# A change to a kernel

A Trainium2 kernel in raw Bass. Each change is traced through the code before it is run; then its result is given, and at the end why.

## The inputs

From the reference program:

~~~python
kernel_name = 'mk_conv_preact_d2_conv_nchw512_6231d8'
~~~

The reference program's inputs, by name, type and shape:

~~~text
x: float32 [16, 512, 32, 32]
L0_conv_q_w: float32 [512, 512]
L0_conv_kv_w: float32 [1024, 512]
L0_conv_dw_w: float32 [512, 1, 3, 3]
L0_conv_dw_b: float32 [512]
L0_conv_bn_gamma: float32 [512]
L0_conv_bn_beta: float32 [512]
L0_conv_bn_mean: float32 [512]
L0_conv_bn_var: float32 [512]
L0_conv_pw_w: float32 [512, 512, 1, 1]
L0_conv_pw_b: float32 [512]
L0_conv_proj_w: float32 [512, 512]
L0_conv_proj_b: float32 [512]
L0_conv_enh1_w: float32 [512, 512]
L0_conv_enh1_b: float32 [512]
L0_conv_enh2_w: float32 [512, 512]
L0_conv_enh2_b: float32 [512]
L1_conv_bias: float32 [512]
L1_conv_up_filter: float32 [12]
L1_conv_down_filter: float32 [12]
~~~

## The kernel

This version passes the check below. Parts that the changes do not touch are left out, as marked.

~~~python
from contextlib import ExitStack
import concourse.bass as bass
from concourse import mybir
F32 = mybir.dt.float32
F32R = mybir.dt.float32r
I32 = mybir.dt.int32
U32 = mybir.dt.uint32
ALU = mybir.AluOpType
ACT = mybir.ActivationFunctionType
AX = mybir.AxisListType
P = 128
B, C, H, W = 16, 512, 32, 32
N = H * W
CT = C // P
NT = N // P
HALF = 512
HEADS, POOL = 8, 7
AG = POOL * POOL
PAIR = 2 * AG
AGS = HEADS * AG
HD = C // HEADS
SCALE = float(HD) ** -0.5
GROUP = C // 32
GN_EPS, BN_EPS = 1e-5, 1e-5
SLOPE, CLAMP, ROOT2 = 0.2, 256.0, 2.0 ** 0.5
# ... lines 26 to 28 left out
MR, MC = 4, 8
PHASES = (2 * H + TAPS - 2) // 2
WH, WW = MR + 5, MC + 5
WIN_N = WH * WW
PT_N = 4 * MR * MC
ROWS, COLS = range(0, PHASES, MR), range(0, PHASES, MC)
PADH = 5 + ROWS[-1] + MR
SPANS = [(max(0, n - 5), max(0, 5 - n), min(W, n + MC) - max(0, n - 5)) for n in COLS]
PATCHES = [(m, n) for m in ROWS for n in COLS]
# ... lines 38 to 45 stand in the diff
NORM_PARTS = 6
COLS_AT = {ROWS_AT + POOL: (0, 1, 2), ROWS_AT + POOL + 1: (3, 4), ROWS_AT + POOL + 2: (5, 6)}
POOL_XT = (3, 5, 7)
# ... lines 49 to 54 left out
Z_AT = {ITEMS * pair + SECTION_PATCHES[z][-1] // 2 + 2: (pair, z) for pair in range(2) for z in range(3)}
Z_LAST = (1, 2)
def z_bank(pair, z, c):
    return 2 * ((3 * pair + z) % 2) + c
def down_part(p):
# ... lines 60 to 62 left out
    return (z, slice(k_lo - first, k_hi - first), slice(l_lo, l_hi),
            slice(k_lo - k0, k_hi - k0), slice(l_lo - l0, l_hi - l0))
def build(nc, x, wq, wk, wvT, pwT, projT, proj, w1T, w2T, dw_w, dw_b, bn_g, bn_b, bn_m, bn_v, pw_b,
          proj_b, enh1_b, enh2_b, bias, up_f, down_f, out, agent_dram, filt_dram):
    with ExitStack() as ctx:
        def sb(name, shape, dt=F32):
            return ctx.enter_context(nc.sbuf_tensor(name, shape, dt))
        def overlay(name, shape):
            with nc.sbuf_tensor(name, shape, F32) as full:
                pass
            return full, sb(name + "_r", shape, F32R)
        def sem(name):
            return ctx.enter_context(nc.semaphore(name))
        w_q, w_k, w_vT, w_projT, w_p1 = [sb(n, [P, CT, C]) for n in ("w_q", "w_k", "w_vT", "w_projT", "w_p1")]
# ... lines 77 to 83 stand in the diff
        par = sb("par", [P, 8, CT])
        tapb = sb("tapb", [P, CT])
        b1p = sb("b1p", [P, CT])
        area = sb("area", [P, POOL, POOL])
        xin = sb("xin", [P, CT, N])
        xn, xn_r = overlay("xn", [P, CT, N])
        x2, x2_r = overlay("x2", [P, CT, N])
        reg_m, reg_m_r = overlay("reg_m", [P, HEADS // 2, C])
# ... lines 92 to 97 left out
        mix_out = prep[0:AG, MIX:MIX + C]
        mix_in = prep[:, MIX + C:MIX + C + CT * AG].rearrange("p (t i j) -> p t i j", i=POOL, j=POOL)
        pwo = prep[:, AGS + 3 * CT * AG:AGS + 4 * CT * AG].rearrange("p (t a) -> p t a", a=AG)
        xwin, reg_f = overlay("xwin", [P, RING, C])
        f_hi = reg_f[0:PAIR]
        reg_a, reg_a_r = overlay("reg_a", [P, NT * C + NT * AGS + 3 * CT * AGS])
        def part(start, *shape, of=reg_a):
            n = 1
            for k in shape:
                n *= k
            names = "abcd"[:len(shape)]
            return of[:, start:start + n].rearrange(f"p ({' '.join(names)}) -> p {' '.join(names)}",
                                                       **dict(zip(names, shape)))
        xT, pT = part(0, NT, C), part(NT * C, NT, AGS)
        pxT = part(NT * (C + AGS), CT, AGS)
        g_k_hi, g_q_hi = [part(NT * (C + AGS) + k * CT * AGS, CT, AGS, of=reg_a_r) for k in (1, 2)]
        g_k_lo = reg_m_r[:].rearrange("p t c -> p (t c)")[:, AGS:AGS + CT * AGS].rearrange("p (t a) -> p t a", t=CT)
        x_ring = [reg_f[:, 0:2], reg_f[:, 2:4], part(NT * (C + AGS), 2, C, of=reg_a_r)]
        BAND_N = PADH * WW
        XPAD = CT * len(COLS) * BAND_N
        xpad_run = part(0, CT, len(COLS), BAND_N)
        xpad = part(0, CT, len(COLS), BAND_N).rearrange("p t n (h w) -> p t n h w", w=WW)
        LOW = 2 * len(COLS) * BAND_N
        f_lo = part(LOW, CT, C, of=reg_a_r)[0:PAIR]
        m_lo = part(LOW + CT * C, CT, C, of=reg_a_r)[0:PAIR]
# ... lines 123 to 128 stand in the diff
        qT_hi = reg_y_r[:, CT * N:2 * CT * N].rearrange("p (n t s) -> p n t s", n=NT, t=4)
        qT_lo = x2_r[:].rearrange("p c (h t s) -> p (c h) t s", h=2, t=4)
        kmax_run, ksum_run = reg_y[:, 0:AGS], reg_y[:, AGS:2 * AGS]
        qp = reg_y[:, 2 * AGS:6 * AGS].rearrange("p (s a) -> p s a", s=4)
        g_q_lo = reg_y_r[:, 6 * AGS:(6 + CT) * AGS].rearrange("p (t a) -> p t a", t=CT)
        YPT = RING * HALF
        rowsum = reg_y[:, YPT:YPT + CT * POOL * W].rearrange("p (t i w) -> p t i w", t=CT, i=POOL)
        CPAD = YPT + CT * POOL * W
# ... lines 137 to 142 stand in the diff
        at_in = reg_y[0:PAIR, ATI:ATI + CT * P].rearrange("p (t d) -> p t d", t=HEADS // 2)
        kmax = sb("kmax", [PAIR, HEADS // 2])
        ones = sb("ones", [P, 1])
        krec = sb("krec", [PAIR, HEADS // 2])
        qmax, qsum = sb("qmax", [P, 2, HEADS]), sb("qsum", [P, 2, HEADS])
        bns = sb("bns", [P, CT, 2, 6])
        stat = sb("stat", [P, CT, 2])
        gs = sb("gs", [P, CT, 2])
        small = sb("small", [P, 8, CT])
        nv, ny, nt1, nt2 = [small[:, k, :] for k in range(4)]
        rstd, shift = [small[:, 4 + k, :] for k in range(2)], [small[:, 6 + k, :] for k in range(2)]
        idle = [sb(f"idle{j}", [P, 8]) for j in range(2)]
        carried = [0, 0]
        fzero = x2[0:2, 1, HALF:HALF + FILT]
        frow = [x2[0:WIN_N, 2, 2 * MR * j:2 * MR * j + 2 * MR] for j in range(2)]
        fcol = [x2[0:WIN_N, 3, 2 * MC * j:2 * MC * j + 2 * MC] for j in range(2)]
        psum = ctx.enter_context(nc.psum_tensor("psum", [P, 8, HALF], F32))
# ... lines 160 to 166 left out
        v_op, v_tap, v_p1, v_b1, v_dn, v_bias = [sem(n) for n in ("v_op", "v_tap", "v_p1", "v_b1", "v_dn", "v_bias")]
# ... lines 168 to 177 left out
        pw_ready, pwo_ready = sem("pw_ready"), sem("pwo_ready")
        at_stored, at_loaded, at_turned, at_ready = sem("at_stored"), sem("at_loaded"), sem("at_turned"), sem("at_ready")
# ... lines 180 to 185 stand in the diff
        sk_made, sT_ready, kmax_run_ready = sem("sk_made"), sem("sT_ready"), sem("kmax_run_ready")
        kmax_turned, kmax_ready, kmax_spread = sem("kmax_turned"), sem("kmax_ready"), sem("kmax_spread")
# ... lines 188 to 197 left out
        h1_made, h1_ready, o_made, x2_ready = sem("h1_made"), sem("h1_ready"), sem("o_made"), sem("x2_ready")
        border_ready = sem("border_ready")
        xpad_ready = [sem("xpad_ready_act"), sem("xpad_ready_dve")]
        win_made, win_ready = sem("win_made"), sem("win_ready")
        up_made, relu_ready, up_read = sem("up_made"), sem("relu_ready"), sem("up_read")
# ... lines 203 to 210 left out
        def row(v):
            return v.rearrange("(a n) -> a n", a=1)
# ... lines 213 to 224 stand in the diff
            return reg_y_r[:, 6 * AGS + HALF * k:6 * AGS + HALF * k + HALF]
        def pT_ring(n, k):
            if n % 4 < 2:
                return part(NT * (C + AGS) + AGS * (2 * (n % 4) + k), AGS, of=reg_a_r)
            return g_k_lo[:, 2 * (n % 4 - 2) + k, :]
        def xT_low_part(eng, n):
            return eng.tensor_tensor(xT_ring(n, 1), xT[:, n, :], xT_ring(n, 0).bitcast(F32), ALU.subtract)
# ... lines 232 to 234 left out
        def _(sp):
            def load_x(i, first=False):
                for t in range(CT):
                    sp.dma_start(xin[:, t, :], x[i].rearrange("(t p) n -> t p n", p=P)[t])\
                        .then_inc(x_first[t] if first else x_loaded, 16)
            def load_pw():
                sp.dma_start(w_pwT, tiles(pwT)).then_inc(pw_load, 16)
            def mix_bounce(i):
                sp.wait_ge(mix_ready, i + 1)
                sp.dma_start(agent_dram[1].rearrange("(a c) -> a c", a=AG), mix_out).then_inc(mix_stored, 16)
                sp.wait_ge(mix_stored, 16 * i + 16)
                sp.dma_start(mix_in.rearrange("p t i j -> p t (i j)"),
                             agent_dram[1].rearrange("(t p a) -> p t a", t=CT, p=P)).then_inc(mix_loaded, 16)
            def agent_bounce(i, first=False):
                sp.wait_ge(pwo_ready, i + 1)
                sp.dma_start(agent_dram[0].rearrange("(t p a) -> p t a", t=CT, p=P), pwo).then_inc(at_stored, 16)
                sp.wait_ge(at_stored, 16 * i + 16)
                if not first:
                    sp.wait_ge(at_turned, i)
                for hh in range(2):
                    src = agent_dram[0].rearrange("(t h i d) -> h i t d", t=HEADS // 2, h=2, i=AG)[hh]
                    sp.dma_start(at_in[AG * hh:AG * hh + AG, :, HD * hh:HD * hh + HD], src).then_inc(at_loaded, 16)
            def store(b, pair, half):
                sp.wait_ge(z_ready, 12 * b + 6 * pair + (4 if half == 0 else 6))
                for c in range(2):
                    t = 2 * pair + c
                    sp.dma_start(out[b].rearrange("(t p) n -> t p n", p=P)[t, :, HALF * half:HALF * half + HALF],
                                 x2[:, t, HALF * half:HALF * half + HALF]).then_inc(x2_moved, 16)
            load_x(0, first=True)
            sp.wait_ge(pool_setup, 1)
            sp.dma_start(m_bias[0:AG, :], row(proj_b).broadcast_to([AG, C])).then_inc(row_load, 16)
            sp.dma_start(x2[0:AG, 0, 0:C], row(enh2_b).broadcast_to([AG, C])).then_inc(x2_moved, 16)
            sp.dma_start(filt_dram, fzero).then_inc(f_store, 16)
            sp.wait_ge(f_store, 16)
            for j, f in enumerate((up_f, down_f)):
                sp.dma_start(filt_dram[j:j + 1, 16:16 + TAPS], row(f)).then_inc(f_store, 16)
            sp.wait_ge(f_store, 48)
            for j in range(2):
                for dst, start, steps in ((frow[j], 10, [[2, WH], [0, WW], [1, 2 * MR]]),
                                          (fcol[j], 2, [[0, WH], [2, WW], [1, 2 * MC]])):
                    sp.dma_start(dst,
                                 bass.AP(tensor=filt_dram.tensor, offset=FILT * j + start, ap=steps)).then_inc(f_load, 16)
            mix_bounce(0)
# ... lines 278 to 291 stand in the diff
                    mix_bounce(b + 1)
                store(b, 1, 0)
# ... lines 294 to 296 left out
            with sp.Fori(0, B - 1, 1) as b:
                image(b, True)
            image(B - 1, False)
            sp.wait_ge(x2_moved, 16 + 16 * 8 * B)
        @block.gpsimd
        def _(pool):
            links = [0]
            def link(ins, base, carried=True):
                links[0] += 1
                ins.then_inc(pchain, 1)
                pool.wait_ge(pchain, base + links[0])
                if not carried:
                    carry(pool, 0)
            pool.memset(ident[:], 0.0)
# ... lines 311 to 316 stand in the diff
            for i, (r0, r1) in enumerate(WIN):
                for par_j in range(2):
# ... lines 319 to 321 left out
            link(pool.affine_select(out=ident[:], in_=ident[:], compare_op=ALU.not_equal, fill=1.0, base=0,
                                    pattern=[[-1, P]], channel_multiplier=1), 0)
# ... lines 324 to 342 stand in the diff
                    ins = pool.tensor_scalar(pooled[:, t], pooled[:, t], rstd[0][:, t:t + 1],
                                             shift[0][:, t:t + 1], ALU.mult, ALU.add)
                ins.then_inc(pn_ready, 1)
                pool.wait_ge(mix_loaded, 16 * i + 16)
                carry(pool, 0)
                link(pool.memset(cpad, 0.0), base, carried=False)
                for t in range(CT):
                    ins = pool.tensor_copy(cpad[:, t, 1:1 + POOL, 1:1 + POOL], mix_in[:, t])
                link(ins, base)
                pool.wait_ge(v_tap, 1)
                for k in range(9):
                    win = cpad[:, :, k // 3:k // 3 + POOL, k % 3:k % 3 + POOL]
                    tap = tapw[:, :, k:k + 1].rearrange("p t (a b) -> p t a b", a=1).broadcast_to([P, CT, POOL, POOL])
                    if k == 0:
                        link(pool.tensor_tensor(conv, win, tap, ALU.mult), base)
                    else:
                        link(pool.tensor_tensor(ctmp, win, tap, ALU.mult), base)
                        link(pool.tensor_tensor(conv, conv, ctmp, ALU.add), base)
                c3 = conv.rearrange("p t i j -> p t (i j)")
                tb = tapb[:].rearrange("p (t o) -> p t o", o=1).broadcast_to([P, CT, AG])
                link(pool.tensor_tensor(c3, c3, tb, ALU.add), base, carried=False)
                pool.tensor_scalar(c3, c3, 0.0, None, ALU.max).then_inc(conv_ready, 1)
            agent_conv(0, 0)
            assert links[0] == PCHAIN_BEFORE, ("PCHAIN_BEFORE", links[0])
            def image(b, ahead):
                links[0] = 0
                base = PCHAIN_BEFORE + PCHAIN_IMAGE * b
                for n in range(NT):
                    pool.wait_ge(qrec_ready, NT * b + n + 1)
                    e = qp[:, n % 4, :].rearrange("p (h a) -> p h a", h=HEADS)
                    r = qsum[:, n % 2, :].rearrange("p (h o) -> p h o", o=1).broadcast_to([P, HEADS, AG])
                    pool.tensor_tensor(e, e, r, ALU.mult).then_inc(qp_ready, 1)
# ... lines 375 to 390 left out
                carry(pool, 0)
                border(0)
                border(1)
                for i in range(8):
                    nh, f = i // 4, i % 4
                    cs = slice(HALF * nh, HALF * nh + HALF)
                    pool.wait_ge(h1_full, 8 * b + i + 1)
# ... lines 398 to 408 stand in the diff
                image(b, True)
            image(B - 1, False)
        @block.scalar
        def _(act):
            def copy(out_, in_, scale=1.0):
                return act.activation(out_, in_, ACT.Copy, scale=scale)
            def norm_x(i, t):
                act.wait_ge(norm_ready, i + 1)
                act.activation(xn[:, t, :], xin[:, t, :], ACT.Identity, scale=rstd[0][:, t:t + 1],
                               bias=shift[0][:, t:t + 1]).then_inc(xn_ready, 1)
            def turn_agents(i):
                act.wait_ge(at_turned, i + 1)
                copy(at_bd, psum[:, 1, 0:AGS].rearrange("p (t a) -> p t a", a=PAIR), SCALE).then_inc(at_ready, 1)
            def g_copy(i, g):
                act.wait_ge(g_made, 8 * i + g + 1)
                copy((g_k_hi if g < CT else g_q_hi)[:, g % CT, :], psum[:, 4 + g % 4, 0:AGS]).then_inc(g_high, 1)
            def x_split(i, n):
# ... lines 426 to 429 left out
                copy(ring(n, 0), xn[:, :, token_tile(n)]).then_inc(x_high, 1)
# ... lines 431 to 433 left out
            for dst, src, loaded in ((pw_in, proj, p1_load), (p1_in, w1T, p1_load), (w_pwT, pwT, pw_load), (w_k[:], wk, kq_load),
                                     (w_q[:], wq, kq_load), (w_vT[:], wvT, v_load), (w_projT[:], projT, proj_load),
                                     (w2_in, w2T, w2_load)):
                act.dma_start(dst, tiles(src)).then_inc(loaded, 16)
# ... lines 438 to 444 left out
            def image(b, ahead):
                def xT_copy(n):
                    act.wait_ge(xT_made, NT * b + n + 1)
                    copy(xT[:, n, :], psum[:, 4, :]).then_inc(xT_ready[0], 1)
                def sT_copy(n):
                    act.wait_ge(sk_made, NT * b + n + 1)
                    copy(pT[:, n, :], psum[:, n % 2, 0:AGS]).then_inc(sT_ready, 1)
# ... lines 452 to 457 left out
                def xT_split(n):
# ... lines 459 to 463 left out
                    copy(xT_ring(n, 0), xT[:, n, :]).then_inc(xT_high, 1)
                def p_split(n):
                    act.wait_ge(kexp_ready, NT * b + n + 1)
                    copy(pT_ring(n, 0), pT[:, n, :]).then_inc(p_high, 1)
                def px_copy(t):
                    act.wait_ge(px_made, 4 * b + t + 1)
                    copy(pxT[:, t, :], psum[:, PX_BANKS[t], 0:AGS]).then_inc(px_ready, 1)
                def qT_copy(n):
                    act.wait_ge(qT_made, NT * b + n + 1)
                    copy(qT_hi[0:PAIR, n], psum[0:PAIR, 6, :].rearrange("p (t n) -> p t n", t=4))\
# ... lines 474 to 500 left out
                for t in range(4):
                    act.wait_ge(f_made, 4 * b + t + 1)
                    copy(f_hi[:, t, :], psum[0:PAIR, 4 + t, :], krec[:, t:t + 1]).then_inc(f_ready, 1)
                for t in range(1, 4):
                    act.wait_ge(m_made, 4 * b + t + 1)
                    copy(m_hi[:, t, :], psum[0:PAIR, t, :], krec[:, t:t + 1]).then_inc(m_high, 1)
                for i in range(8):
                    nh, f = i // 4, i % 4
                    act.wait_ge(h1_made, 8 * b + i + 1)
                    act.activation(h1_hi[:, f, HALF * nh:HALF * nh + HALF], psum[:, (4 + i) % 8, :], ACT.Relu,
                                   bias=b1p[:, f:f + 1]).then_inc(h1_ready, 1)
                def pad(t, n):
                    c0, at, cn = SPANS[n]
                    act.activation(xpad[:, t, n, 5:5 + H, at:at + cn],
                                   x2[:, t, :].rearrange("p (h w) -> p h w", h=H)[:, :, c0:c0 + cn],
                                   ACT.Identity, scale=rstd[1][:, t:t + 1], bias=shift[1][:, t:t + 1])\
                        .then_inc(xpad_ready[0], 1)
                act.wait_ge(norm1_ready, 2 * b + 1)
                for n in range(len(COLS)):
# ... lines 520 to 526 stand in the diff
                        .then_inc(relu_ready, 1)
                win_copy(0)
                win_copy(1)
                relu(0)
                for s in range(STEPS):
                    if s + 2 < STEPS:
                        win_copy(s + 2)
                    if s + 1 < STEPS:
# ... lines 535 to 554 left out
        def _(dve):
            links = [0]
            def link(ins, base, carried=True):
                links[0] += 1
                ins.then_inc(chain, 1)
                dve.wait_ge(chain, base + links[0])
                if not carried:
                    carry(dve, 1)
            def rsqrt(v, y, base, part=None):
                a, c = nt1[:, 0:v.shape[1]], nt2[:, 0:v.shape[1]]
                if part in (None, 0):
                    link(dve.tensor_scalar(a.bitcast(U32), v.bitcast(U32), 1, None, ALU.logical_shift_right), base)
                    link(dve.tensor_scalar(y.bitcast(I32), a.bitcast(I32), -1.0, float(0x5F3759DF), ALU.mult, ALU.add), base)
                    link(dve.tensor_scalar(v, v, -0.5, None, ALU.mult), base)
                for step in range(1, 4):
                    if part in (None, step):
                        link(dve.tensor_tensor(a, y, v, ALU.mult), base)
                        link(dve.tensor_tensor(c, a, y, ALU.mult), base)
                        link(dve.scalar_tensor_tensor(y, c, 1.5, y, ALU.add, ALU.mult), base)
            def bn_stats(src, t, half):
                return dve.bn_stats(bns[:, t, half, :], src[:, t, HALF * half:HALF * half + HALF])
            def channel_stats(tiles_, base, ready):
                for t in tiles_:
                    ins = dve.bn_aggr(stat[:, t, :], bns[:, t])
                ts = slice(tiles_[0], tiles_[-1] + 1)
                link(ins, base)
                link(dve.tensor_tensor(nt1[:, 0:len(tiles_)], stat[:, ts, 0], stat[:, ts, 0], ALU.mult), base)
                dve.tensor_tensor(stat[:, ts, 1], stat[:, ts, 1], nt1[:, 0:len(tiles_)], ALU.add).then_inc(ready, 1)
            def group_norm(made, i, bank, which, tiles_, base, ready, part=None):
                n = len(tiles_)
                ts = slice(tiles_[0], tiles_[-1] + 1)
                if part in (None, 0):
# ... lines 587 to 592 left out
                if part is None:
                    rsqrt(nv[:, 0:n], rstd[which][:, ts], base)
                elif 1 <= part <= 4:
                    rsqrt(nv[:, 0:n], rstd[which][:, ts], base, part - 1)
                if part in (None, NORM_PARTS - 1):
                    dve.scalar_tensor_tensor(shift[which][:, ts], gs[:, ts, 0], -1.0, rstd[which][:, ts], ALU.mult, ALU.mult)\
                        .then_inc(ready, 1)
            def pool_rows(i_img, i):
                r0, r1 = WIN[i]
                src = xin[:].rearrange("p t (h w) -> p t w h", h=H)[:, :, :, r0:r1]
                return dve.tensor_reduce(rowsum[:, :, i, :], src, AX.X, ALU.add)
# ... lines 604 to 607 left out
            def mix_copy(i, bank):
                dve.wait_ge(mix_made, i + 1)
                dve.tensor_copy(mix_out, psum[0:AG, bank, :]).then_inc(mix_ready, 1)
            def pwo_copy(i, bank, first=False):
# ... lines 612 to 614 left out
                dve.tensor_tensor(pwo, psum[:, bank, 0:CT * AG].rearrange("p (t a) -> p t a", t=CT),
                                  par[:, 5, :].rearrange("p (t o) -> p t o", o=1).broadcast_to([P, CT, AG]), ALU.add)\
                    .then_inc(pwo_ready, 1)
            def x_rest(i, n):
                dve.wait_ge(x_high, NT * i + n + 1)
                dve.tensor_tensor(ring(n, 1), xn[:, :, token_tile(n)], ring(n, 0).bitcast(F32), ALU.subtract)\
                    .then_inc(x_low, 1)
            def g_rest(i, g):
                dve.wait_ge(g_high, 8 * i + g + 1)
                hi, lo = (g_k_hi, g_k_lo) if g < CT else (g_q_hi, g_q_lo)
                dve.tensor_tensor(lo[:, g % CT, :], psum[:, 4 + g % 4, 0:AGS], hi[:, g % CT, :].bitcast(F32), ALU.subtract)\
# ... lines 626 to 643 left out
            link(dve.tensor_tensor(ny, ny, par[:, 1, :], ALU.mult), 0)
            link(dve.tensor_tensor(nt1, par[:, 0, :], par[:, 3, :], ALU.subtract), 0)
            link(dve.tensor_tensor(nt1, nt1, ny, ALU.mult), 0)
            link(dve.tensor_tensor(tapb[:], nt1, par[:, 2, :], ALU.add), 0)
            dve.tensor_tensor(tapw[:], tapw[:], ny.rearrange("p (t o) -> p t o", o=1).broadcast_to([P, CT, 9]),
                              ALU.mult).then_inc(v_tap, 1)
            mix_copy(0, 7)
            for t in range(CT):
                dve.wait_ge(pe_p1, t + 1)
                dve.tensor_copy(w_p1[:, t, :], psum[:, t, :]).then_inc(v_p1, 1)
# ... lines 654 to 665 stand in the diff
            pwo_copy(0, 5, first=True)
            dve.wait_ge(pe_dn, 1)
            dve.tensor_copy(op_dn[:].rearrange("p a b -> p (a b)"), psum[:, 6, 0:WIN_N]).then_inc(v_dn, 1)
            dve.wait_ge(w2_load, 16)
            link(dve.tensor_copy(flat(w_2T_hl[:, 0]), flat(w2_in)), 0)
            dve.tensor_tensor(flat(w_2T_hl[:, 1]), flat(w2_in), flat(w_2T_hl[:, 0]).bitcast(F32), ALU.subtract).then_inc(w_split, 1)
# ... lines 672 to 675 left out
            assert links[0] == CHAIN_BEFORE, ("CHAIN_BEFORE", links[0])
            def image(b, ahead):
                links[0] = 0
                base = CHAIN_BEFORE + CHAIN_IMAGE * b
# ... lines 680 to 690 left out
                def k_sub(n):
                    if n == 0:
                        dve.wait_ge(kmax_spread, b + 1)
                    dve.tensor_tensor(pT[:, n, :], pT[:, n, :], psum[:, 1, 0:AGS], ALU.subtract).then_inc(ksub_ready, 1)
# ... lines 695 to 697 left out
                def q_sub(n):
# ... lines 699 to 701 left out
                    dve.tensor_tensor(qp[:, n % 4, :].rearrange("p (h a) -> p h a", h=HEADS), s,
                                      qmax[:, n % 2, :].rearrange("p (h o) -> p h o", o=1).broadcast_to([P, HEADS, AG]),
                                      ALU.subtract).then_inc(qsub_ready, 1)
# ... lines 705 to 711 left out
                def qT_rest(n):
                    hi, src = qT_hi[0:PAIR, n], psum[0:PAIR, 6 + n % 2, :].rearrange("p (t n) -> p t n", t=4)
                    if n % 2:
                        dve.wait_ge(qT_made, NT * b + n + 1)
                        dve.tensor_copy(hi, src).then_inc(qT_ready[1], 1)
                    dve.wait_ge(qT_ready[n % 2], 4 * b + n // 2 + 1)
                    dve.tensor_tensor(qT_lo[0:PAIR, n], src, hi.bitcast(F32), ALU.subtract).then_inc(qT_low, 1)
# ... lines 719 to 765 left out
                for hh in range(2):
                    r, c = slice(HD * hh, HD * hh + HD), slice(AG * hh, AG * hh + AG)
# ... lines 768 to 772 left out
                def rest(low, high, src, t, ready, n):
                    dve.wait_ge(ready, n)
                    return dve.scalar_tensor_tensor(low[:, t, :], src, krec[:, t:t + 1], high[:, t, :].bitcast(F32),
                                                    ALU.mult, ALU.subtract)
# ... lines 777 to 779 left out
                link(dve.scalar_tensor_tensor(m_tmp, psum[0:PAIR, 0, :], krec[:, 0:1], m_bias[:], ALU.mult, ALU.add), base)
                link(dve.tensor_copy(m_hi[:, 0, :], m_tmp), base)
                link(dve.tensor_tensor(m_lo[:, 0, :], m_tmp, m_hi[:, 0, :].bitcast(F32), ALU.subtract), base, carried=False)
# ... lines 783 to 792 left out
                def pad(t, n):
                    c0, at, cn = SPANS[n]
                    dve.tensor_scalar(xpad[:, t, n, 5:5 + H, at:at + cn],
                                      x2[:, t, :].rearrange("p (h w) -> p h w", h=H)[:, :, c0:c0 + cn],
                                      rstd[1][:, t:t + 1], shift[1][:, t:t + 1], ALU.mult, ALU.add)\
                        .then_inc(xpad_ready[1], 1)
                for i in range(NT):
                    t, cs = i // 2, slice(HALF * (i % 2), HALF * (i % 2) + HALF)
                    dve.wait_ge(o_made, NT * b + i + 1)
                    dve.tensor_tensor(x2[:, t, cs], psum[:, (4 + i) % 8, :], xin[:, t, cs], ALU.add).then_inc(x2_ready, 1)
                    if i:
                        dve.wait_ge(x2_ready, NT * b + i)
                        ins = bn_stats(x2, (i - 1) // 2, (i - 1) % 2)
# ... lines 806 to 814 left out
                link(bn_stats(x2, CT - 1, 1), base, carried=False)
                channel_stats(range(2, CT), base, stat1_ready)
                def leaky(s):
# ... lines 818 to 823 stand in the diff
                    dve.tensor_scalar(y, y, CLAMP / ROOT2, -CLAMP / ROOT2, ALU.min, ALU.max).then_inc(y_ready, 1)
                def z_add(pair, z):
                    dve.wait_ge(z_made, 6 * b + 3 * pair + z + 1)
                    if z:
                        dve.wait_ge(z_ready, 12 * b + 6 * pair + 2 * z)
                    r0, r1 = SECTION_ROWS[z]
                    for c in range(2):
# ... lines 831 to 836 stand in the diff
                        z_add(*Z_AT[s])
                    if 0 <= s - NORM1_AT < NORM_PARTS:
                        group_norm(gstat1_ready, 2 * b + 1, 3, 1, range(2, CT), base, norm1_ready, s - NORM1_AT)
# ... lines 840 to 868 left out
                if ahead:
# ... lines 870 to 873 left out
                    assert links[0] == CHAIN_IMAGE, ("CHAIN_IMAGE", links[0])
# ... lines 875 to 878 left out
        def _(pe):
            def mm(out_, lhsT, rhs, start, stop, **kw):
                return pe.matmul(out_, lhsT, rhs, start=start, stop=stop, **kw)
            def mm3(out_, a_hi, a_lo, b_hi, b_lo, first, last):
                mm(out_, a_hi, b_lo, first, False)
                mm(out_, a_lo, b_hi, False, False)
                return mm(out_, a_hi, b_hi, False, last)
            def group_stats(i, bank, tiles_, ready, made):
                pe.wait_ge(ready, i + 1)
                ts = slice(tiles_[0], tiles_[-1] + 1)
                mm(psum[:, bank, 0:2 * len(tiles_)], gmean[:], stat[:, ts, :].rearrange("p t s -> p (t s)"), True, True)\
                    .then_inc(made, 1)
            def mix(i, bank):
                pe.wait_ge(pn_ready, i + 1)
                for t in range(CT):
                    ins = mm(psum[0:AG, bank, P * t:P * t + P], pooled[:, t].rearrange("p i j -> p (i j)"), ident[:],
                             True, True)
                ins.then_inc(mix_made, 1)
            def pointwise(i, bank):
                pe.wait_ge(pw_load, 16 * (i + 1))
                pe.wait_ge(conv_ready, i + 1)
                for o in range(CT):
                    for k in range(CT):
                        ins = mm(psum[:, bank, AG * o:AG * o + AG], w_pwT[:, k, P * o:P * o + P],
                                 conv[:, k].rearrange("p i j -> p (i j)"), k == 0, k == CT - 1)
                ins.then_inc(pw_ready, 1)
            def turn_agents(i):
                pe.wait_ge(at_loaded, 32 * (i + 1))
                for t in range(HEADS // 2):
                    ins = pe.transpose(psum[:, 1, PAIR * t:PAIR * t + PAIR], at_in[:, t, :], ident[0:PAIR, 0:PAIR])
                ins.then_inc(at_turned, 1)
            def fold_agents(i, prior):
                pe.wait_ge(at_ready, i + 1)
                for g in range(8):
                    prior(g)
                    w = w_k if g < CT else w_q
                    for t in range(HEADS // 2):
                        ins = mm(psum[:, 4 + g % 4, PAIR * t:PAIR * t + PAIR], w[:, t, P * (g % CT):P * (g % CT) + P],
# ... lines 917 to 922 left out
            for m in range(CT):
                for k in range(CT):
                    ins = mm(psum[:, m, :], pw_in[:, k, P * m:P * m + P], p1_in[:, k, :], k == 0, k == CT - 1)
                ins.then_inc(pe_p1, 1)
            pe.wait_ge(par_load, 16 * 9)
            for m in range(CT):
                for k in range(CT):
                    ins = mm(psum[:, 6, m:m + 1], p1_in[:, k, P * m:P * m + P], par[:, 7, k:k + 1], k == 0, k == CT - 1)
# ... lines 931 to 933 left out
            pe.wait_ge(v_op, 1)
            pe.transpose(psum[:, 6, 0:WIN_N], x2[0:WIN_N, 1, 0:PT_N], ident[0:WIN_N, 0:WIN_N]).then_inc(pe_dn, 1)
# ... lines 936 to 946 left out
                if g >= 4:
                    pe.wait_ge(g_low, g - 3)
# ... lines 949 to 954 stand in the diff
                def k_scores(n):
                    if n >= 2:
                        pe.wait_ge(sT_ready, NT * b + n - 1)
                    pe.wait_ge(x_low, NT * b + n + 1)
                    for k in range(CT):
                        ins = mm3(psum[:, n % 2, 0:AGS], ring(n, 0)[:, k, :], ring(n, 1)[:, k, :],
                                  g_k_hi[:, k, :], g_k_lo[:, k, :], k == 0, k == CT - 1)
                    ins.then_inc(sk_made, 1)
                def turn_max():
                    pe.wait_ge(kmax_run_ready, b + 1)
                    for t in range(4):
                        ins = pe.transpose(psum[0:PAIR, 0, P * t:P * t + P], kmax_run[:, PAIR * t:PAIR * t + PAIR], ident[:])
                    ins.then_inc(kmax_turned, 1)
                def spread_max():
                    pe.wait_ge(kmax_ready, b + 1)
                    for t in range(4):
                        ins = mm(psum[:, 1, PAIR * t:PAIR * t + PAIR], kmax[:, t:t + 1].broadcast_to([PAIR, P]),
                                 ident[0:PAIR, 0:PAIR], True, True)
                    ins.then_inc(kmax_spread, 1)
                def turn_x(n):
# ... lines 975 to 978 left out
                    for k in range(CT):
                        ins = pe.transpose(psum[:, 4 + n % 2, P * k:P * k + P], xn[:, k, token_tile(n)], ident[:])
                    ins.then_inc(xT_made, 1)
                def q_scores(n):
# ... lines 983 to 986 left out
                    for k in range(CT):
                        ins = mm3(psum[:, 2 + n % 2, 0:AGS], ring(n, 0)[:, k, :], ring(n, 1)[:, k, :],
                                  g_q_hi[:, k, :], g_q_lo[:, k, :], k == 0, k == CT - 1)
                    ins.then_inc(sq_made, 1)
                def aggregate_x(n):
# ... lines 992 to 1000 left out
                    for t in range(CT):
                        ts = slice(P * t, P * t + P)
                        ins = mm3(psum[:, PX_BANKS[t], 0:AGS], xT_ring(n, 0)[:, ts], xT_ring(n, 1)[:, ts],
# ... lines 1004 to 1008 left out
                def turn_q(n):
# ... lines 1010 to 1012 left out
                    for t in range(4):
                        ins = pe.transpose(psum[0:PAIR, 6 + n % 2, P * t:P * t + P],
                                           qp[:, n % 4, PAIR * t:PAIR * t + PAIR], ident[:])
# ... lines 1016 to 1034 left out
                for t in range(4):
                    for k in range(CT):
                        ins = mm(psum[:, 0, PAIR * t:PAIR * t + PAIR], w_vT[:, k, P * t:P * t + P],
# ... lines 1038 to 1040 left out
                for t in range(4):
                    ins = mm(psum[0:PAIR, 1, t:t + 1], ksum_run[:, PAIR * t:PAIR * t + PAIR], ones[:], True, True)
                ins.then_inc(ksum_made, 1)
                pe.wait_ge(agg_ready, b + 1)
                for t in range(4):
# ... lines 1046 to 1049 left out
                    mm(psum[0:PAIR, 4 + t, :], agg[:, t, :], w_p1[:, t, :], True, True).then_inc(f_made, 1)
                for t in range(4):
# ... lines 1052 to 1055 left out
                    mm(psum[0:PAIR, t, :], agg[:, t, :], w_projT[:, t, :], True, True).then_inc(m_made, 1)
                for i in range(8):
# ... lines 1058 to 1065 left out
                    ns, fs = slice(4 * nh, 4 * nh + 4), slice(P * f, P * f + P)
                    for t in range(4):
                        ins = mm3(psum[:, (4 + i) % 8, :], f_hi[:, t, fs], f_lo[:, t, fs],
                                  qT_hi[0:PAIR, ns, t, :], qT_lo[0:PAIR, ns, t, :], t == 0, t == 3)
                    ins.then_inc(h1_made, 1)
                for i in range(NT):
# ... lines 1072 to 1074 left out
                    bank = psum[:, (4 + i) % 8, :]
                    for t in range(4):
                        mm3(bank, qT_hi[0:PAIR, i, t, :], qT_lo[0:PAIR, i, t, :], m_hi[:, t, :], m_lo[:, t, :], t == 0, False)
                    for k in range(CT):
                        ts = slice(P * i, P * i + P)
                        ins = mm3(bank, h1_hi[:, k, ts], h1_lo[:, k, ts], w_2T_hl[:, 0, k, :], w_2T_hl[:, 1, k, :],
                                  False, k == CT - 1)
                    ins.then_inc(o_made, 1)
                    if i == 5:
                        pe.wait_ge(x2_ready, NT * b + 4)
                        group_stats(2 * b, 7, range(2), stat1_ready, gstat1_ready)
# ... lines 1086 to 1091 stand in the diff
                        for c in range(2):
                            at = P * (2 * j + c)
                            ins = pe.transpose(psum[0:WIN_N, 4 + s % 2, at:at + P],
                                               xpad_run[:, 2 * pair + c, n // MC, WW * m:WW * (m + WH)], ident[:])
                    ins.then_inc(win_made, 1)
                def up(s):
# ... lines 1098 to 1105 stand in the diff
                    for j in range(2):
                        p = 2 * item + j
                        z, ks, ls, ws, wl = down_part(p)
                        first, last = p == SECTION_PATCHES[z][0], p == SECTION_PATCHES[z][-1]
                        if first and 3 * pair + z >= 2:
                            pe.wait_ge(z_ready, 12 * b + 2 * (3 * pair + z) - 2)
                        if first and (pair, z) == (0, 1):
                            pe.wait_ge(gs_read[1], 2 * b + 2)
                        if first and (pair, z) == (1, 0) and ahead:
                            pe.wait_ge(gs_read[0], b + 2)
                        if first and (pair, z) == (1, 1) and ahead:
                            pe.wait_ge(mix_ready, b + 2)
                        for c in range(2):
                            out_ = psum[:, z_bank(pair, z, c), :].rearrange("p (k l) -> p k l", l=W)[:, ks, ls]
                            at = P * (2 * j + c)
                            ins = mm(out_, ypt[:, s % RING, at:at + P], op_dn[:, ws, wl], first, last, skip_group_check=True)
                        if last:
                            ins.then_inc(z_made, 1)
                pe.wait_ge(border_ready, CT * b + 2)
                for j in range(2):
# ... lines 1126 to 1132 stand in the diff
                        pe.wait_ge(x2_ready, NT * b + NT)
                    if s + 2 == ITEMS:
                        pe.wait_ge(border_ready, CT * (b + 1))
                        for j in range(2):
                            pe.wait_ge(xpad_ready[j], 2 * len(COLS) * (b + 1))
                    if s + 2 < STEPS:
                        cut(s + 2)
                    if s + 1 < STEPS:
# ... lines 1141 to 1156 left out
                    if s == TURN_AT:
                        turn_agents(b + 1)
# ... lines 1159 to 1165 stand in the diff
                            pe.wait_ge(g_low, 8 * (b + 1) + g - 3)
                    fold_agents(b + 1, prior)
# ... lines 1168 to 1170 left out
def kernel(**inputs):
# ... lines 1172 to 1177 left out
    arrays = {
        "x": a("x").reshape(B, C, N),
        "wq": a("L0_conv_q_w"), "wk": kv[:C], "wvT": kv[C:].T,
        "pwT": a("L0_conv_pw_w").reshape(C, C).T,
        "projT": a("L0_conv_proj_w").T, "proj": a("L0_conv_proj_w"),
        "w1T": a("L0_conv_enh1_w").T, "w2T": a("L0_conv_enh2_w").T,
        "dw_w": a("L0_conv_dw_w").reshape(C, 9), "dw_b": a("L0_conv_dw_b"),
# ... lines 1185 to 1188 left out
        "bias": a("L1_conv_bias"), "up_f": a("L1_conv_up_filter")[::-1], "down_f": a("L1_conv_down_filter"),
# ... lines 1190 to 1193 left out
    out = nc.dram_tensor("out", (B, C, N), F32, kind="ExternalOutput").ap()
    agent_dram = nc.dram_tensor("agent_scratch", (2, C * AG), F32, kind="Internal").ap()
# ... lines 1196 to 1198 left out
    return got.reshape(B, C, H, W)
~~~

## The check

Each version is built for the chip and then run in the instruction-level simulator with its race detector on. The run must end, and the outputs must be finite and agree with the reference within bounds. A version can fail by a data race, a semaphore race, a deadlock, NaN or inf, wrong values, a read of memory that it has not written, or a refusal by the build. The simulator fills memory that was never written with NaN and refuses most reads of bytes that still belong to an earlier tile.

## Change 1, to the kernel above

~~~diff
--- before.py
+++ after.py
@@ -38,8 +38,8 @@
 ITEMS = len(PATCHES) // 2
 STEPS = 2 * ITEMS
 RING = 4
-CHAIN_BEFORE, CHAIN_IMAGE = 36, 77
-PCHAIN_BEFORE, PCHAIN_IMAGE = 24, 27
+CHAIN_BEFORE, CHAIN_IMAGE = 37, 77
+PCHAIN_BEFORE, PCHAIN_IMAGE = 24, 30
 STAT1_AT, NORM1_AT, PAD1_AT = 1, 2, 8
 BN_AT, ROWS_AT, STAT_AT, NORM_AT, XN_AT = 4, 12, 17, 18, 24
 MIX_AT, PW_AT, TURN_AT = 27, 42, 47
@@ -77,7 +77,8 @@
         w_2T_hl = sb("w_2T_hl", [P, 2, CT, C], F32R)
         ident = sb("ident", [P, P])
         gmean = sb("gmean", [P, P])
-        op_up = sb("op_up", [WIN_N + 2, 2, PT_N])
+        op_up = sb("op_up", [WIN_N + 1, PT_N])
+        op_up_hl = sb("op_up_hl", [WIN_N + 2, 2, PT_N], F32R)
         op_dn = sb("op_dn", [PT_N, WH, WW])
         m_bias = sb("m_bias", [PAIR, C])
         tapw = sb("tapw", [P, CT, 9])
@@ -123,6 +124,7 @@
         m_tmp = part(LOW + 2 * CT * C, C)[0:PAIR]
         h1_tmp = part(LOW + 2 * CT * C, 2, HALF)
         pw_in, p1_in, w2_in = [part(k * CT * C, CT, C) for k in range(3)]
+        op_in = part(3 * CT * C, PT_N)[0:WIN_N + 2]
         reg_y, reg_y_r = overlay("reg_y", [P, 2 * CT * N])
         h1_hi = reg_y_r[:, 0:CT * N].rearrange("p (t n) -> p t n", t=CT)
         h1_lo = xn_r
@@ -137,6 +139,9 @@
         cpad = reg_y[:, CPAD:CPAD + CT * (POOL + 2) ** 2].rearrange("p (t i j) -> p t i j", t=CT, i=POOL + 2)
         PWT = CPAD + CT * (POOL + 2) ** 2
         w_pwT = reg_y[:, PWT:PWT + CT * C].rearrange("p (t n) -> p t n", t=CT)
+        BIAS_ROWS = slice(96, WIN_N + 2)
+        BIAS = PWT + CT * C + CT * P
+        bias_in = reg_y[:, BIAS:BIAS + 2 * P]
         ypt = reg_y[:, 0:RING * HALF].rearrange("p (s c) -> p s c", c=HALF)
         agg = sb("agg", [P, HEADS // 2, PAIR])
         ATI = PWT + CT * C
@@ -180,6 +185,9 @@
         g_made = sem("g_made")
         g_high, g_low = sem("g_high"), sem("g_low")
         x_high, x_low = sem("x_high"), sem("x_low")
+        op_split, bias_place, bias2_load = sem("op_split"), sem("bias_place"), sem("bias2_load")
+        bias_high, bias_low = sem("bias_high"), sem("bias_low")
+        win_low = sem("win_low")
         xT_high, p_high, p_low, px_step = sem("xT_high"), sem("p_high"), sem("p_low"), sem("px_step")
         xT_low = [sem("xT_low_dve"), sem("xT_low_pool")]
         bias_load = sem("bias_load")
@@ -213,12 +221,14 @@
         def token_tile(nt):
             start = 2 * P * (nt // 2) + nt % 2
             return slice(start, start + 2 * P - 1, 2)
-        def carry(eng, mine):
+        def carry(eng, mine, rows=slice(0, P)):
             k = carried[mine] % 8
             carried[mine] += 1
-            eng.tensor_tensor(idle[mine][:, k:k + 1], ident[:, 0:1], ident[:, 1:2], ALU.mult)
+            return eng.tensor_tensor(idle[mine][rows, k:k + 1], ident[rows, 0:1], ident[rows, 1:2], ALU.mult)
         def ring(n, k):
             return x_ring[n % 3][:, k, :].rearrange("p (t s) -> p t s", t=CT)
+        def xwin_hi(s):
+            return reg_f[0:WIN_N, s % 2, :]
         def xT_ring(n, k):
             if n % 3 < 2:
                 return reg_f[:, 2 * (n % 3) + k, :]
@@ -278,14 +288,14 @@
             agent_bounce(0, first=True)
             def image(b, ahead):
                 sp.wait_ge(px_made, CT * (b + 1))
-                for pair in range(2):
-                    sp.dma_start(xwin[WIN_N + pair:WIN_N + pair + 1].rearrange("p k (j c) -> p (k j) c", j=2),
-                                 bass.AP(tensor=bias.tensor, offset=2 * P * pair, ap=[[0, 2 * RING], [1, 2 * P]]))\
-                        .then_inc(bias_load, 16)
+                sp.dma_start(xwin[WIN_N:WIN_N + 1].rearrange("p k (j c) -> p (k j) c", j=2),
+                             bass.AP(tensor=bias.tensor, offset=0, ap=[[0, 2 * RING], [1, 2 * P]])).then_inc(bias_load, 16)
                 if ahead:
                     sp.wait_ge(x2_ready, 8 * b + 8)
                     load_x(b + 1)
                     load_pw()
+                sp.wait_ge(bias_place, b + 1)
+                sp.dma_start(bias_in[WIN_N + 1:WIN_N + 2, :], row(bias[2 * P:4 * P])).then_inc(bias2_load, 16)
                 store(b, 0, 0)
                 store(b, 0, 1)
                 if ahead:
@@ -311,6 +321,7 @@
             pool.memset(gmean[:], 1.0 / GROUP)
             pool.memset(ones[:], 1.0)
             pool.memset(op_up[:], 1.0)
+            pool.memset(op_in, 1.0)
             for t in (m_bias, agg):
                 pool.memset(t[:], 0.0)
             link(pool.memset(fzero, 0.0), 0)
@@ -324,19 +335,19 @@
             gv = gmean[:].rearrange("p (g c) -> p g c", c=GROUP)
             link(pool.affine_select(out=gv, in_=gv, compare_op=ALU.is_ge, fill=0.0, base=0,
                                     pattern=[[-GROUP, P // GROUP], [0, GROUP]], channel_multiplier=1), 0)
-            pool.affine_select(out=op_up[:, 0], in_=op_up[:, 0], compare_op=ALU.is_ge, fill=0.0, base=WIN_N,
-                               pattern=[[0, PT_N]], channel_multiplier=-1)
-            pool.affine_select(out=op_up[:, 1], in_=op_up[:, 1], compare_op=ALU.is_ge, fill=0.0, base=-WIN_N - 1,
+            pool.affine_select(out=op_in, in_=op_in, compare_op=ALU.is_ge, fill=0.0, base=-WIN_N - 1,
                                pattern=[[0, PT_N]], channel_multiplier=1)
             pool.affine_select(out=gv, in_=gv, compare_op=ALU.is_ge, fill=0.0, base=GROUP - 1,
                                pattern=[[GROUP, P // GROUP], [0, GROUP]], channel_multiplier=-1).then_inc(pool_setup, 1)
-            def agent_conv(i, base):
+            def agent_conv(i, base, between=None):
                 pool.wait_ge(pool_ready, i + 1)
                 carry(pool, 0)
                 pool.memset(at_in, 0.0)
                 link(pool.tensor_tensor(pooled.rearrange("p t i j -> p t (i j)"), pooled.rearrange("p t i j -> p t (i j)"),
                                         area[:].rearrange("p i j -> p (i j)").rearrange("p (o n) -> p o n", o=1)
                                         .broadcast_to([P, CT, AG]), ALU.mult), base)
+                if between:
+                    between()
                 pool.wait_ge(norm_ready, i + 1)
                 carry(pool, 0)
                 for t in range(CT):
@@ -398,11 +409,30 @@
                     pool.tensor_tensor(h1_lo[:, f, cs], h1_tmp[:, i % 2, :], h1_hi[:, f, cs].bitcast(F32), ALU.subtract)\
                         .then_inc(h1_low, 1)
                 pool.wait_ge(x2_ready, NT * b + NT)
+                link(carry(pool, 0), base)
+                carry(pool, 0, BIAS_ROWS)
+                pool.memset(bias_in[BIAS_ROWS], 0.0).then_inc(bias_place, 1)
+                pool.wait_ge(bias_place, b + 1)
                 carry(pool, 0)
                 border(2)
                 border(3)
+                def bias_rows():
+                    pool.wait_ge(bias2_load, 16 * (b + 1))
+                    carry(pool, 0)
+                    src = bias_in[BIAS_ROWS].rearrange("p (o c) -> p o c", o=1).broadcast_to([WIN_N + 2 - 96, 2, 2 * P])
+                    for k, s_ in ((0, ITEMS), (1, ITEMS + 1)):
+                        hi, lo = [reg_f[BIAS_ROWS, 2 * h + s_ % 2, :].rearrange("p (j c) -> p j c", j=2) for h in range(2)]
+                        pool.wait_ge(up_made, STEPS * b + s_ - 1)
+                        link(carry(pool, 0), base)
+                        carry(pool, 0, BIAS_ROWS)
+                        pool.tensor_copy(hi, src).then_inc(bias_high, 1)
+                        pool.wait_ge(bias_high, 2 * b + k + 1)
+                        pool.tensor_tensor(lo, src, hi.bitcast(F32), ALU.subtract).then_inc(bias_low, 1)
+                        pool.wait_ge(bias_low, 2 * b + k + 1)
                 if ahead:
-                    agent_conv(b + 1, base)
+                    agent_conv(b + 1, base, bias_rows)
+                else:
+                    bias_rows()
                 if ahead:
                     assert links[0] == PCHAIN_IMAGE, ("PCHAIN_IMAGE", links[0])
             with pool.Fori(0, B - 1, 1) as b:
@@ -520,7 +550,10 @@
                     pad(0, n)
                 def win_copy(s):
                     act.wait_ge(win_made, STEPS * b + s + 1)
-                    copy(xwin[0:WIN_N, s % RING, :], psum[0:WIN_N, 4 + s % 2, :]).then_inc(win_ready, 1)
+                    dst = xwin[0:WIN_N, s % RING, :] if s < ITEMS else xwin_hi(s)
+                    if ITEMS <= s < ITEMS + 2:
+                        act.wait_ge(bias_low, 2 * b + s - ITEMS + 1)
+                    copy(dst, psum[0:WIN_N, 4 + s % 2, :]).then_inc(win_ready, 1)
                 def relu(s):
                     act.wait_ge(up_made, STEPS * b + s + 1)
                     act.activation(ypt[:, s % RING, :], psum[:, 6 + s % 2, :], ACT.Relu, scale=1.0 - SLOPE)\
@@ -654,12 +687,15 @@
             dve.wait_ge(pe_b1, 1)
             dve.tensor_tensor(b1p[:], psum[:, 6, 0:CT], par[:, 6, :], ALU.add).then_inc(v_b1, 1)
             dve.wait_ge(f_load, 16 * 4)
-            for j, dst, gain in ((0, op_up[0:WIN_N, 0], 4.0), (0, op_up[0:WIN_N, 1], 4.0), (1, x2[0:WIN_N, 1, 0:PT_N], ROOT2)):
+            for j, dst, gain in ((0, op_up[0:WIN_N], 4.0), (0, op_in[0:WIN_N], 4.0), (1, x2[0:WIN_N, 1, 0:PT_N], ROOT2)):
                 ins = dve.scalar_tensor_tensor(
                     dst.rearrange("p (r s) -> p r s", r=2 * MR),
                     frow[j].rearrange("p (r o) -> p r o", o=1).broadcast_to([WIN_N, 2 * MR, 2 * MC]), gain,
                     fcol[j].rearrange("p (o s) -> p o s", o=1).broadcast_to([WIN_N, 2 * MR, 2 * MC]), ALU.mult, ALU.mult)
             ins.then_inc(v_op, 1)
+            dve.wait_ge(v_op, 1)
+            link(dve.tensor_copy(op_up_hl[:, 0], op_in), 0)
+            dve.tensor_tensor(op_up_hl[:, 1], op_in, op_up_hl[:, 0].bitcast(F32), ALU.subtract).then_inc(op_split, 1)
             dve.wait_ge(row_load, 16)
             dve.wait_ge(x2_moved, 16)
             dve.tensor_tensor(m_bias[0:AG, :], m_bias[0:AG, :], x2[0:AG, 0, 0:C], ALU.add).then_inc(v_bias, 1)
@@ -818,6 +854,12 @@
                     dve.wait_ge(relu_ready, STEPS * b + s + 1)
                     y = ypt[:, s % RING, :]
                     dve.scalar_tensor_tensor(y, psum[:, 6 + s % 2, :], SLOPE, y, ALU.mult, ALU.add).then_inc(up_read, 1)
+                def win_rest(s):
+                    dve.wait_ge(win_ready, STEPS * b + s + 1)
+                    if s < ITEMS + 2:
+                        dve.wait_ge(bias_low, 2 * b + s - ITEMS + 1)
+                    dve.tensor_tensor(reg_f[0:WIN_N, 2 + s % 2, :], psum[0:WIN_N, 4 + s % 2, :],
+                                      xwin_hi(s).bitcast(F32), ALU.subtract).then_inc(win_low, 1)
                 def clamp(s):
                     dve.wait_ge(up_read, STEPS * b + s + 1)
                     y = ypt[:, s % RING, :]
@@ -831,6 +873,8 @@
                         xs = x2[:, 2 * pair + c, W * r0:W * r1]
                         dve.tensor_tensor(xs, psum[:, z_bank(pair, z, c), 0:W * (r1 - r0)], xs, ALU.add).then_inc(z_ready, 1)
                 for s in range(STEPS):
+                    if ITEMS <= s + 2 < STEPS:
+                        win_rest(s + 2)
                     leaky(s)
                     clamp(s)
                     if s in Z_AT:
@@ -949,6 +993,7 @@
             fold_agents(0, first_prior)
             pe.wait_ge(v_bias, 1)
             pe.wait_ge(w_split, 1)
+            pe.wait_ge(op_split, 1)
             pe.wait_ge(v_load, 16)
             pe.wait_ge(proj_load, 16)
             def image(b, ahead):
@@ -1086,6 +1131,8 @@
                 def cut(s):
                     if s >= 2:
                         pe.wait_ge(win_ready, STEPS * b + s - 1)
+                    if s - 2 >= ITEMS:
+                        pe.wait_ge(win_low, ITEMS * b + s - 1 - ITEMS)
                     pair, item = s // ITEMS, s % ITEMS
                     for j in range(2):
                         m, n = PATCHES[2 * item + j]
@@ -1098,8 +1145,14 @@
                     pe.wait_ge(win_ready, STEPS * b + s + 1)
                     if s >= 2:
                         pe.wait_ge(up_read, STEPS * b + s - 1)
-                    rows, pair = slice(0, WIN_N + 2), s // ITEMS
-                    mm(psum[:, 6 + s % 2, :], op_up[:, pair, :], xwin[rows, s % RING, :], True, True).then_inc(up_made, 1)
+                    rows, bank = slice(0, WIN_N + 2), psum[:, 6 + s % 2, :]
+                    if s < ITEMS:
+                        ins = mm(bank, op_up[:], xwin[0:WIN_N + 1, s % RING, :], True, True)
+                    else:
+                        pe.wait_ge(win_low, ITEMS * b + s + 1 - ITEMS)
+                        ins = mm3(bank, op_up_hl[:, 0, :], op_up_hl[:, 1, :], reg_f[rows, s % 2, :], reg_f[rows, 2 + s % 2, :],
+                                  True, True)
+                    ins.then_inc(up_made, 1)
                 def down(s):
                     pe.wait_ge(y_ready, STEPS * b + s + 1)
                     pair, item = s // ITEMS, s % ITEMS
@@ -1126,7 +1179,7 @@
                     pe.wait_ge(xpad_ready[j], 2 * len(COLS) * b + len(COLS))
                 cut(0)
                 cut(1)
-                pe.wait_ge(bias_load, 32 * (b + 1))
+                pe.wait_ge(bias_load, 16 * (b + 1))
                 up(0)
                 for s in range(STEPS + 1):
                     if s == 0:
@@ -1159,7 +1212,7 @@
                 if ahead:
                     def prior(g):
                         if g < 2:
-                            pe.wait_ge(win_ready, STEPS * (b + 1))
+                            pe.wait_ge(win_low, ITEMS * (b + 1))
                         elif g < 4:
                             pe.wait_ge(up_read, STEPS * (b + 1))
                         else:
~~~

### Trace

1. Hunks in order.
- CHAIN_BEFORE goes 36→37, PCHAIN_IMAGE 27→30.
- `op_up` becomes [118,128] F32; `op_up_hl` [119,2,128] F32R is new.
- `op_in` is new, in `reg_a`; `bias_in` is new, in `reg_y`.
- Six semaphores are added. `carry` gains `rows` and returns its instruction; `xwin_hi` is added.
- SP: one bias row goes to row 117 of `xwin`; a second DMA fills `bias_in` row 118.
- Pool: setup of `op_in`; `bias_rows`, run inside `agent_conv` or alone.
- ACT: `win_copy` uses two slots from step ITEMS on.
- DVE: builds `op_in` and `op_up_hl`; adds `win_rest`.
- PE: new waits in `cut`, `up` and `prior`; `mm3` for the second pair.

2. Sizes. WIN_N = 9·13 = 117, PT_N = 128. The printed definition of TAPS is absent; with 12 taps PHASES = 37, giving 10·5 = 50 patches, ITEMS 25, STEPS 50. The formulas below use s and these values of ITEMS and STEPS.

3. Space. Printed tensors before the change, bytes per partition: five weights 40960, `w_2T_hl` 16384, `ident`/`gmean` 1024, `op_up` 1024, `op_dn` 468, `m_bias` 2048, `tapw` 144, small parameters 356, `xin`/`xn`/`x2` 49152, `reg_m` 8192, `xwin` 8192, `reg_a` 11936·4 = 47744, `reg_y` 32768, `agg` 1568, the rest about 612. The sum is about 210636. The change adds 1536−1024 = 512, giving 211148 against about 208 KiB. It fits; lines 92 to 97 could hold an allocation and are not printed, but they look to hold views.

4. `op_in`. Is it overwritten before use? It is columns 6144..6271 of `reg_a`; `w2_in` ends at 6144 and the third x ring starts at 7232. `pT[:, 5, :]` covers 6056..6447, written by `sT_copy` after `sk_made`. PE runs `pe.wait_ge(op_split, 1)` before image 0, so that write is later.
Contents: memset 1, then `affine_select` with base −118 keeps only row 118; row 117 is 0. DVE fills rows 0..116 after `f_load`, which SP issues after `pool_setup`, incremented on a later Pool instruction than the select. DVE waits `v_op`, copies with `link`, then subtracts. The link count is +1 = 37. The Trainium skill warns that a same-engine read after write needs a semaphore; both reads have one.

5. `op_up`. Row 117 stays 1 from the memset and rows 0..116 are the filter; `xwin` row 117 is bias[0:256] over eight copies. K = 118 on both operands. The wait on `bias_load` of 16 per image matches one DMA.

6. `bias_in`. CPAD = 2048+896 = 2944, PWT = 3268, ATI = 5316, BIAS = 5828, end 6084 < 8192. `w_pwT` ends at 5316, `at_in` at 5828. Only `qT_hi` n=3 (5632..6143, rows 0..97) overlaps. Its reads for image b end by `o_made`, before `x2_ready` NT·b+NT, which Pool awaits before the memset. Its write in image b+1 is by DVE, and DVE waited `bias_low` in `win_rest(25)` and `win_rest(26)`, after Pool's last reads. Could the DMA meet the memset? SP waits `bias_place` b+1, and Pool waits `bias2_load` 16(b+1) before reading. Both are single streams, with one DMA in flight.

7. Pool writes of rows 96..118. The start 96 with 23 partitions is within a quadrant; source and outputs are [23,2,256]. For s_=25 the slots are 1 and 3 and the wait is `up_made` ≥ 50b+24, so `up(21)` and `up(23)` are done. For s_=26 the slots are 0 and 2 with `up_made` ≥ 50b+25, so `up(24)` and `up(22)` are done. These overwrite window rows 96..116: ACT's `win_copy(25)` and `(26)` wait `bias_low` 2b+1 and 2b+2, then rewrite rows 0..116, and DVE waits the same counts before writing lo. Row 117 becomes 0 against a zero operand row; row 118 is bias hi and lo against 1. Later copies never touch rows 117 and 118.
The subtract waits `bias_high`, so the same-engine read is guarded.

8. Slot reuse with two slots. `win_copy(27)` writes hi slot 1. ACT's preceding `relu(25)` waited `up_made` 50b+26, so `up(25)` is finished; `up(25)` itself waited `win_low` 1, so `win_rest(25)`'s read of that slot is finished too. `win_rest(27)` writes slot 3 after `win_ready` 28, which comes after the same `up(25)`. The last trip, s=49, has the same distances.

9. PSUM. `win_rest(s)` reads bank 4+s%2 after `win_ready`, so ACT's read of that bank is over. `cut(s)` with s−2 ≥ ITEMS waits `win_low` 25b+s−26: at s=27 that is 1, `win_rest(25)`; at s=49 it is 23, `win_rest(47)`. The final `prior(0..1)` waits 25(b+1), and `win_rest` runs for s+2 = 25..49, 25 times. The counts agree. VectorE takes only one tensor from PSUM here, and its output is 4 bytes wide.

10. Counters. PCHAIN: one `link(carry)` before the memset plus two in `bias_rows`, 27+3 = 30. `bias_rows` uses the image's `base`, also the one passed to `agent_conv`. The last image skips the assert, but its base is right. The link order is program order in both paths.

11. Deadlock around the switch. Does Pool reach `bias_rows` in time? `agent_conv` first waits `pool_ready`; column sums run at ROWS_AT+POOL.. = 19, 20, 21, so DVE has them before step 23, where `win_rest(25)` waits `bias_low`. The increment of `pool_ready` is in lines left out. `norm_ready` comes at NORM_AT+5 = 23, after `win_rest(25)` in that DVE step, so a wait on it ahead of `bias_rows` would have closed a cycle; `between()` stands before it. `up(24)` needs `win_ready` 25 and `up_read` 23 (`leaky(22)`), both earlier, so `bias_low` 2 is reachable. `bias2_load` needs SP past `x2_ready` and the x load only.

12. Deadlock in steady state. DVE at step s now needs `cut(s+2)`, at the head of PE step s, and ACT's copy. PE at step s needs `win_rest(s+1)`, which DVE does at step s−1 before `leaky(s−1)`, already awaited. `z_add` at item+2 needs `down(item)`, in PE step item+1; of the new `win_low` counts PE by then needs only those up to `win_rest(item+2)`, from DVE step item. PE `mix` at 27 needs norm from step 23; `turn_agents` at 47 needs `pwo_copy`, whose step is not printed but follows PW_AT 42. The printed order closes no cycle.

13. Matmul form. `mm3(..., True, True)` starts on the first of three and stops on the third; all four operands are F32R views of 119 rows, M 128, N 512 = one bank. `up_made` rides on the last, and the Trainium skill says matmuls complete in program order. Banks 6 and 7 are still guarded by `up_read` s−1.

14. Weighing. No fault was found. The riskiest new accesses are Pool's writes into live ring slots, closed by `pool.wait_ge(up_made, STEPS * b + s_ - 1)` with the `bias_low` waits, and the two-slot reuse, closed by `relu`'s `up_made` wait. What remains is unprinted schedule lines and tight space. The forecast is a pass.

Verdict before the run: it passes the check (chance of passing: 85 in 100).

### Result

The version passed the check.

## Why change 1 passed

A near version failed with a data race:

~~~text
RaceCondition: Serialization hazard (Pool instruction with Q7 core 6 writing SBUF partitions 96-111 then Pool instruction with Q7 core 0 writing SBUF partitions 96-111): the earlier instruction is Pool instruction #103 and engine Pool is only synchronized with Pool instructions through #102 when the current instruction issues; two Q7 cores both reading, or both writing, the same 16 SBUF partitions at the same time can corrupt data and hang the Pool engine (seen on trn2 hardware). Make the Pool engine wait for the earlier instruction's completion before it issues the current one.
Earlier instruction:
[cut]
~~~

From that version to this one (the hunks that bear on the fault; 4 others are left out):

~~~diff
--- before.py
+++ after.py
@@ -40,5 +40,5 @@
 RING = 4
 CHAIN_BEFORE, CHAIN_IMAGE = 37, 77
-PCHAIN_BEFORE, PCHAIN_IMAGE = 24, 27
+PCHAIN_BEFORE, PCHAIN_IMAGE = 24, 30
 STAT1_AT, NORM1_AT, PAD1_AT = 1, 2, 8
 BN_AT, ROWS_AT, STAT_AT, NORM_AT, XN_AT = 4, 12, 17, 18, 24
@@ -222,8 +222,8 @@
             start = 2 * P * (nt // 2) + nt % 2
             return slice(start, start + 2 * P - 1, 2)
-        def carry(eng, mine):
+        def carry(eng, mine, rows=slice(0, P)):
             k = carried[mine] % 8
             carried[mine] += 1
-            eng.tensor_tensor(idle[mine][:, k:k + 1], ident[:, 0:1], ident[:, 1:2], ALU.mult)
+            return eng.tensor_tensor(idle[mine][rows, k:k + 1], ident[rows, 0:1], ident[rows, 1:2], ALU.mult)
         def ring(n, k):
             return x_ring[n % 3][:, k, :].rearrange("p (t s) -> p t s", t=CT)
@@ -412,6 +410,9 @@
                         .then_inc(h1_low, 1)
                 pool.wait_ge(x2_ready, NT * b + NT)
+                link(carry(pool, 0), base)
+                carry(pool, 0, BIAS_ROWS)
+                pool.memset(bias_in[BIAS_ROWS], 0.0).then_inc(bias_place, 1)
+                pool.wait_ge(bias_place, b + 1)
                 carry(pool, 0)
-                pool.memset(bias_in[BIAS_ROWS], 0.0).then_inc(bias_place, 1)
                 border(2)
                 border(3)
@@ -423,8 +424,10 @@
                         hi, lo = [reg_f[BIAS_ROWS, 2 * h + s_ % 2, :].rearrange("p (j c) -> p j c", j=2) for h in range(2)]
                         pool.wait_ge(up_made, STEPS * b + s_ - 1)
-                        carry(pool, 0)
+                        link(carry(pool, 0), base)
+                        carry(pool, 0, BIAS_ROWS)
                         pool.tensor_copy(hi, src).then_inc(bias_high, 1)
                         pool.wait_ge(bias_high, 2 * b + k + 1)
                         pool.tensor_tensor(lo, src, hi.bitcast(F32), ALU.subtract).then_inc(bias_low, 1)
+                        pool.wait_ge(bias_low, 2 * b + k + 1)
                 if ahead:
                     agent_conv(b + 1, base, bias_rows)
~~~

The new start-96 Pool instructions are the easiest place to break. For an operand starting at partition 96, Q7 core 0 serves 96-111. For a full-height operand, core 6 does. Both must not write those partitions at once; this rule comes from the message. The Trainium skill adds that successive Pool instructions are no barrier between cores.

The near version issued a full-height `carry(pool, 0)` directly before `pool.memset(bias_in[BIAS_ROWS], 0.0)`, and again before `pool.tensor_copy(hi, src)`. The message shows core 6 then core 0 on 96-111, with instruction #103 not waited for. The likely pair is the first such carry and the memset; the message as printed does not name the operations.

Here `link(carry(pool, 0), base)` waits for the full-height carry before anything starts at 96. `carry(pool, 0, BIAS_ROWS)` then keeps the next carry on the same core map. On the way back, `pool.wait_ge(bias_place, b + 1)` and `pool.wait_ge(bias_low, 2 * b + k + 1)` finish the start-96 work before a full-height instruction follows. Whether removing only one of these waits fails was not run.

On a chip. No chip run of this version is shown, and a pass in the simulator leaves that open.

The trace in hindsight. The forecast was right. Its reasons were incomplete: step 7 found the start of 96 and step 10 counted the three added links, giving 30, yet neither asked which Q7 core serves 96-111 or why those waits exist. The decisive risk was never examined. Steps 8, 9, 11 and 12 soundly closed slot reuse, PSUM order and the switch. One clause is false: step 11 says `bias2_load` needs SP past `x2_ready` and the x load only, but SP also waits `sp.wait_ge(bias_place, b + 1)`, as step 6 says; Pool makes that increment before `bias_rows`, so the conclusion of step 11 stands. Steps 3, 11 and 12 leaned on left-out lines for `prep`, for the increment of `pool_ready` and for `pwo_copy`; the pass settles that the build fits and the simulated run ends.

To carry over. When a Pool instruction starting at a nonzero partition is added, recount its Q7 cores from that start and check for a completion wait both before and after it against full-height Pool neighbours touching the same 16 partitions.
